# A change to a kernel

A Trainium2 kernel in raw Bass. Each change is traced through the code before it is run; then its result is given, and at the end why.

## The inputs

The reference program's inputs, by name, type and shape:

~~~text
x: float32 [2, 256, 256]
ctx_768: float32 [2, 4096, 192]
mask_BxS_bf1: bool [2, 256]
mask_BxS2_bf1: bool [2, 4096]
L0_xattn_Wq: float32 [256, 256]
L0_xattn_bq: float32 [256]
L0_xattn_Wk: float32 [192, 256]
L0_xattn_bk: float32 [256]
L0_xattn_Wv: float32 [192, 256]
L0_xattn_bv: float32 [256]
L0_xattn_Wo: float32 [256, 256]
L0_xattn_bo: float32 [256]
L0_attn_Uq: float32 [8, 32, 32]
L0_attn_Vq: float32 [8, 32, 32]
L0_attn_bq: float32 [8, 32]
L0_attn_Uk: float32 [8, 32, 32]
L0_attn_Vk: float32 [8, 32, 32]
L0_attn_bk: float32 [8, 32]
L0_attn_Uv: float32 [8, 32, 32]
L0_attn_Vv: float32 [8, 32, 32]
L0_attn_bv: float32 [8, 32]
L0_ffn_gate_w: float32 [16, 256]
L0_ffn_w1: float32 [16, 256, 128]
L0_ffn_w3: float32 [16, 256, 128]
L0_ffn_w2: float32 [16, 128, 256]
L1_xattn_Wq: float32 [256, 128]
L1_xattn_Wk: float32 [192, 128]
L1_xattn_Wv: float32 [192, 256]
L1_xattn_W_film_in: float32 [256, 512]
L1_xattn_b_film_in: float32 [512]
L1_xattn_W_film_out: float32 [256, 512]
L1_xattn_b_film_out: float32 [512]
L1_xattn_g_norm_in: float32 [256]
L1_xattn_b_norm_in: float32 [256]
L1_xattn_g_norm_out: float32 [256]
L1_xattn_b_norm_out: float32 [256]
L1_xattn_g_ffn: float32 [256]
L1_xattn_b_ffn: float32 [256]
L1_xattn_W1: float32 [256, 1024]
L1_xattn_b1: float32 [1024]
L1_xattn_W2: float32 [1024, 256]
L1_xattn_b2: float32 [256]
L1_xattn_log_dt: float32 [256]
L1_xattn_A_re: float32 [256, 64]
L1_xattn_A_im: float32 [256, 64]
L1_xattn_C_re: float32 [256, 64]
L1_xattn_C_im: float32 [256, 64]
L1_xattn_D_skip: float32 [256]
L1_xattn_mod_gate: float32 []
L1_attn_W_Q: float32 [8, 256, 32]
L1_attn_W_K: float32 [8, 256, 32]
L1_attn_W_V: float32 [8, 256, 32]
L1_attn_W_G: float32 [256, 256]
L1_attn_W_O: float32 [256, 256]
L1_attn_gn_weight: float32 [256]
L1_attn_gn_bias: float32 [256]
L1_ffn_W: float32 [32, 256, 256]
L1_ffn_b: float32 [32, 256]
L1_ffn_ids: int32 [8]
L1_ffn_weights: float32 [8]
~~~

## The kernel

This version passes the check below. Parts that the changes do not touch are left out, as marked.

~~~python
import math
import numpy as np
import concourse.bass as bass
from concourse import mybir
F32 = mybir.dt.float32
BF16 = mybir.dt.bfloat16
F32R = mybir.dt.float32r
I32 = mybir.dt.int32
U8 = mybir.dt.uint8
BYTES = {F32: 4, F32R: 4, BF16: 2, I32: 4, U8: 1}
ALU = mybir.AluOpType
ACT = mybir.ActivationFunctionType
AX = mybir.AxisListType
P = 128
# ... lines 15 to 17 left out
NB = 2
S = 256
# ... lines 20 to 34 left out
class Flag:
    def __init__(self, sem, base):
        self.sem, self.base, self.n = sem, base, 0
    def up(self, ins, by=1):
        self.n += by
        return ins.then_inc(self.sem, by)
    def at(self, n):
        return self.sem, self.base + n
# ... lines 43 to 45 left out
    def do(self, ins, flag=None):
        flag = flag or self.own
# ... lines 48 to 52 left out
    def then(self, ins, flag=None):
        self.do(ins, flag)
        self.wait()
def constants():
# ... lines 57 to 61 left out
    scale = base ** (pos / base_len)
# ... lines 63 to 66 left out
    for power in (1, -1):
        for f, s in ((np.cos, 1.0), (np.sin, sign)):
            t = np.repeat(f(angle) * scale ** power, 2, axis=0) * s
# ... lines 70 to 73 left out
def build(nc, ins, out):
# ... lines 75 to 78 left out
    def sb(name, shape, dt=F32):
        size = -(-math.prod(shape[1:]) * BYTES[dt] // 32) * 32
        spot[0] += size
        assert spot[0] <= END, (name, spot[0] - END)
        return nc.alloc_sbuf_tensor_at(name, shape, dt, offset=spot[0] - size)
    def phase_begins(at=None):
        marks.append(spot[0])
        spot[0] = spot[0] if at is None else at
        flags.append([])
    def phase_ends():
        nc.all_engine_barrier()
        spot[0] = marks.pop()
        idle.extend((f.sem, f.base + f.n) for f in flags.pop())
# ... lines 92 to 95 left out
    def flag(name):
        f = Flag(*idle.pop(0)) if idle else Flag(nc.alloc_semaphore(name), 0)
        flags[-1].append(f)
        return f
# ... lines 100 to 133 left out
        ident_made.up(pool.affine_select(out=ident[:, :], in_=ident[:, :], compare_op=ALU.not_equal, fill=1.0,
                                         base=0, pattern=[[-1, P]], channel_multiplier=1))
    run(start_pool, start_vector)
    def norm_stats(src):
        for i in range(NT):
            vec.do(dve.bn_stats(stats[:, i, :], src[:, i, :]))
# ... lines 140 to 144 left out
    def norm_apply(dst, src):
        dve.wait_ge(*ln_root.at(ln_var.n))
        vec.then(dve.reciprocal(rstd[:, :], rstd[:, :]))
        for i in range(NT):
            vec.do(dve.tensor_scalar(dst[:, i, :], src[:, i, :], mv[:, i, 0:1], rstd[:, i:i + 1],
                                     ALU.subtract, ALU.mult), ln_made)
    def norm_vector(dst, src):
        norm_stats(src)
        norm_apply(dst, src)
# ... lines 154 to 156 left out
    def turn_tensor(src, banks=(0, 1)):
        for kt in range(2):
            for i in range(NT):
                t = pe.transpose(bank[:, banks[kt], i * P:(i + 1) * P], src(i, kt), ident[:, :])
# ... lines 161 to 165 left out
    def project_tensor(srcT, w, bias, first_bank):
        for i in range(NT):
            for kt in range(2):
                t = pe.matmul(bank[:, first_bank + i, 0:D], srcT[:, kt, i * P:(i + 1) * P], w[:, kt, :],
                              start=(kt == 0), stop=(kt == 1 and bias is None))
            if bias is not None:
                t = pe.matmul(bank[:, first_bank + i, 0:D], ones[0:1, 0:P], bias, start=False, stop=True)
# ... lines 173 to 183 left out
    below = spot[0]
# ... lines 185 to 188 left out
    spot[0] = below
# ... lines 190 to 200 left out
    def s4_vector():
# ... lines 202 to 205 left out
        vec.then(dve.tensor_scalar(dt_n[:, :], dt_n[:, :], BIG, None, ALU.subtract))
# ... lines 207 to 220 left out
        for dst, src in zip(wch, (are, aim)):
            for t_ in range(2):
                wch_made.up(dve.tensor_scalar(dst[:, t_, :], src[:, t_, :], dt_p[:, t_:t_ + 1], 2.0 ** -HALVINGS,
# ... lines 224 to 230 left out
    def s4_tensor():
        pe.wait_ge(*wch_made.at(4))
        for k, src in enumerate(s4_src):
# ... lines 234 to 236 left out
            t = pe.transpose(bank[:, 7, k % 4 * P:(k % 4 + 1) * P], src[:, :, :].rearrange("p t n -> p (t n)"), ident[:, :])
            if k in (3, 5):
                s4_turned.up(t)
    def s4_scalar():
        for k, dst in enumerate(s4_dst):
# ... lines 242 to 244 left out
            s4T_made.up(act.copy(dst[:, :], bank[:, 7, k % 4 * P:(k % 4 + 1) * P]))
# ... lines 246 to 297 left out
    def load_key_parts(queue, p, a, q):
        cols = slice(q * 1024, (q + 1) * 1024)
# ... lines 300 to 315 left out
    def keys_sync():
# ... lines 317 to 321 left out
        for name, at, n in WEIGHTS:
# ... lines 323 to 339 left out
        for n in range(NBLK):
# ... lines 341 to 343 left out
            cols = slice(blk * BLK, (blk + 1) * BLK)
# ... lines 345 to 375 left out
    def keys_scalar():
# ... lines 377 to 379 left out
        act.preload_act_table(ACT.Identity)
# ... lines 381 to 394 left out
        def key_high(n, m):
# ... lines 396 to 398 left out
            if m < 2:
                kh_done.up(act.activation(kparts[n % 2][:, m, 0, :], bank[:, 2 + m, :], ACT.Identity, bias=bkc[:, m:m + 1]))
# ... lines 401 to 407 left out
        for n in range(NBLK):
# ... lines 409 to 422 left out
            if n == 8:
                act.preload_act_table(ACT.Exp)
# ... lines 425 to 444 left out
    def keys_vector():
        s4 = s4_vector()
        def split_weights():
            dve.wait_ge(*w_high.at(1))
            w_low.up(dve.tensor_tensor(w1l[:, :], wraw1[:, :], w1h[:, :], ALU.subtract))
            dve.wait_ge(*w_high.at(2))
            w_low.up(dve.tensor_tensor(w2l[0:DCM, :], wraw2[0:DCM, :], w2h[0:DCM, :], ALU.subtract))
        def split_turned(n):
            j = n % 2
            dve.wait_ge(*c_high.at(2 * n + 1))
            c_low.up(dve.tensor_tensor(cl[j][:, :], bank[:, 0, :], ch[j][:, :], ALU.subtract))
            dve.wait_ge(*c_high.at(2 * n + 2))
            c_low.up(dve.tensor_tensor(c2[j][DCM:P, :], bank[0:DCM, 1, :], c2[j][0:DCM, :], ALU.subtract))
        def query(mt):
# ... lines 459 to 465 left out
            q_split.up(dve.tensor_tensor(qparts[:, mt, 1, :], qf[:, :], qparts[:, mt, 0, :], ALU.subtract))
        def key_low(n, m):
            dve.wait_ge(*kh_done.at(3 * n + m + 1))
            if m < 2:
                kl_done.up(dve.scalar_tensor_tensor(kparts[n % 2][:, m, 1, :], bank[:, 2 + m, :], bkc[:, m:m + 1],
                                                    kparts[n % 2][:, m, 0, :], ALU.add, ALU.subtract))
            else:
                kl_done.up(dve.tensor_tensor(kparts[n % 2][:, m, 1, :], bank[:, 2 + m, :], kparts[n % 2][:, m, 0, :],
                                             ALU.subtract))
# ... lines 475 to 512 left out
    def keys_tensor():
# ... lines 514 to 554 left out
        def first_max(n, where):
# ... lines 556 to 567 left out
            for a in range(2):
                rows = slice(HALF_P * a, HALF_P * a + NROW)
# ... lines 570 to 645 left out
    st_made, p_made, pv_made, oT_copied, den_made, o_done = (flag(n) for n in (
        "st_made", "p_made", "pv_made", "oT_copied", "den_made", "o_done"))
# ... lines 648 to 667 left out
    def powers_pool():
        pool.wait_ge(*rabs_made.at(1))
        def ts(dst, src, a, b):
            gps.then(pool.tensor_scalar(dst, src, a, b, ALU.mult, ALU.add))
        def tt(dst, a, b, op):
            gps.then(pool.tensor_tensor(dst, a, b, op))
        def cmul(outr, outi, ar, ai, br, bi, u, v):
            tt(u, ar, br, ALU.mult)
            tt(v, ai, bi, ALU.mult)
            tt(outr, u, v, ALU.subtract)
# ... lines 678 to 702 left out
        def keep(dst, src):
            gps.then(pool.tensor_tensor(dst, src.rearrange("p (q g) -> p q g", q=4),
# ... lines 705 to 718 left out
        def extend(pw, m, cur):
            zb = [q[:, :].rearrange("p (q a g) -> p q a g", q=4, a=1).to_broadcast([P, 4, min(m, LA // 4), 32]) for q in zz[cur]]
            for lo in range(0, m, LA // 4):
                n = min(m, LA // 4)
                cmul(pw[0][:, :, m + lo:m + lo + n, :], pw[1][:, :, m + lo:m + lo + n, :],
                     pw[0][:, :, lo:lo + n, :], pw[1][:, :, lo:lo + n, :],
# ... lines 725 to 741 left out
        at = place[p, "rows"]
# ... lines 743 to 753 left out
    def add_rows(p):
        at = place[p, "rows"]
        rows = slice(0, HALF_P + MAX_ROW + 1)
# ... lines 757 to 761 left out
    def heads_sync():
# ... lines 763 to 783 left out
        swaps = [(n, c, lo) for n, w in enumerate((LA, LB)) for lo in range(0, 4 * w * 32, SWAP_COLS) for c in range(2)]
        def swap_out(at):
            for n, c, lo in swaps[2 * at:2 * at + 2]:
                halves_out.up(sp.dma_start(swap_d[n][c][:, lo:lo + SWAP_COLS], half_of((Ap, Bp)[n], c)[:, lo:lo + SWAP_COLS]), 16)
        def swap_in(at):
            for n, c, lo in swaps[2 * at:2 * at + 2]:
                halves_in.up(sp.dma_start(half_of((Ap, Bp)[n], c)[:, lo:lo + SWAP_COLS], swap_d[n][1 - c][:, lo:lo + SWAP_COLS]), 16)
# ... lines 791 to 803 left out
    def heads_tensor():
        def max_step(p, u):
# ... lines 806 to 814 left out
            for a in range(2):
                rows = slice(HALF_P * a, HALF_P * a + NROW)
# ... lines 817 to 840 left out
        def scores(p, j):
# ... lines 842 to 848 left out
            for c in range(2):
                k0 = (2 * j + c) * P
                for a in range(2):
                    rows = slice(HALF_P * a, HALF_P * a + NROW)
# ... lines 853 to 923 left out
    def heads_scalar():
        def exps(p, u):
# ... lines 926 to 929 left out
            p_made.up(act.activation(pT[:, at % 8, :], bank[:, 4 + (at + 1) % 3, :], ACT.Exp))
# ... lines 931 to 1008 left out
    HA, DA = 8, 32
# ... lines 1010 to 1051 left out
    def expert_low(e):
        j = e % WB
        pool.wait_ge(*wh_split.at(2 * e + 1))
        wl_split.up(pool.tensor_tensor(w13p[j][:, 1, :, :, :], w13[j][:, :, :, :], w13p[j][:, 0, :, :, :], ALU.subtract))
        pool.wait_ge(*wh_split.at(2 * e + 2))
        wl_split.up(pool.tensor_tensor(w2p[j][:, 1, :], w2e[j][:, :], w2p[j][:, 0, :], ALU.subtract))
    FILM_ROWS = (slice(0, P), slice(P, DC))
# ... lines 1059 to 1086 left out
        flag(n) for n in ("mA_zero", "pick_made", "sA_scored", "mA_made", "mA_turned", "mT_made", "sT_made", "pA_made",
                          "oA_made", "oA_divided", "oA_turned", "xA_added"))
# ... lines 1089 to 1120 left out
    def low_tensor():
# ... lines 1122 to 1127 left out
        for k, c in enumerate("qkv"):
            pe.wait_ge(*U_turned.at(k + 1))
            for m in range(2):
                for h in range(4):
                    r = slice(h * DA, (h + 1) * DA)
# ... lines 1133 to 1136 left out
        for m in range(2):
            pe.wait_ge(*xT_made.at(5 + m))
            for k in range(2):
                for h in range(4):
                    r = slice(h * DA, (h + 1) * DA)
# ... lines 1142 to 1144 left out
        for i in range(NT):
            for m in range(2):
                for h in range(4):
                    r, at = slice(h * DA, (h + 1) * DA), (2 * i + m) * DA
# ... lines 1149 to 1151 left out
        def scores(i):
# ... lines 1153 to 1160 left out
            for m in range(2):
                for h in range(4):
                    r = slice(h * DA, (h + 1) * DA)
# ... lines 1164 to 1171 left out
        def key_scores(u):
# ... lines 1173 to 1178 left out
            q = slice(b * S, (b + 1) * S)
            for kc in range(2):
                for h in (h0, h0 + 1):
                    r = slice(h * DA, (h + 1) * DA)
                    pe.matmul(bank[:, 4 + h, kc * S:(kc + 1) * S], qk["k"][r, m, b * S + kc * P:b * S + (kc + 1) * P],
                              qk["q"][r, m, q], start=True, stop=False)
                for h in (h0, h0 + 1):
                    r = slice(h * DA, (h + 1) * DA)
                    t = pe.matmul(bank[:, 4 + h, kc * S:(kc + 1) * S], pick[r, m, :], mT[r, q], start=False, stop=True)
            sT_made.up(t)
        def weigh(b, m):
# ... lines 1190 to 1195 left out
            for kc in range(2):
                for to, row in ((m, 0), (2 + m, 1)):
                    for h in range(4):
                        r = slice(h * DA, (h + 1) * DA)
# ... lines 1200 to 1238 left out
    def low_scalar():
# ... lines 1240 to 1246 left out
        for k in range(2):
            act.wait_ge(*low_up.at(2 + k + 1))
            if k == 0:
                act.wait_ge(*lowb_in.at(48))
                act.wait_ge(*lowq_scaled.at(1))
                qk_made[1].up(act.activation(qk["q"][:, 1, :], bank[:, 6, :], ACT.Identity, bias=lowb[:, 0, 1:2],
                                          scale=float(DA) ** -0.5))
            else:
                qk_made[1].up(act.activation(qk["k"][:, 1, :], bank[:, 7, :], ACT.Identity, bias=lowb[:, 1, 1:2]))
# ... lines 1256 to 1264 left out
        def exps(u):
# ... lines 1266 to 1269 left out
            pA_made.up(act.activation(pA[u % 4][:, :, :, :].rearrange("p h k q -> p (h k q)"),
                                      bank[:, at:at + 2, :].rearrange("p h n -> p (h n)"), ACT.Exp))
# ... lines 1272 to 1365 left out
        def up(e):
            b0 = 2 * (e % 3)
            pe.wait_ge(*wh_split.at(2 * e + 1))
            pe.wait_ge(*wl_split.at(2 * e + 1))
            if e >= 3:
                pe.wait_ge(*hid_done.at(e - 2))
            for k in range(2):
                for n, (wp, xp) in enumerate(PRODUCTS):
                    for kt in range(2):
                        t = pe.matmul(bank[:, b0 + k, :], w13p[e % WB][:, wp, k, kt, :], xTp[:, xp, kt, :],
                                      start=(n == 0 and kt == 0), stop=(n == 2 and kt == 1))
            gu_made.up(t)
# ... lines 1378 to 1403 left out
    def moe_scalar():
# ... lines 1405 to 1415 left out
        for i in range(NT):
            prob_made.up(act.activation(prob[:, i, 0:NE], lg[:, i, :], ACT.Exp, bias=nm[:, i:i + 1], accum_out=den[:, i:i + 1]))
# ... lines 1418 to 1435 left out
    def moe_vector():
        norm_vector(xn, x)
        for kt in range(2):
            dve.wait_ge(*xh_split.at(kt + 1))
            xl_split.up(dve.tensor_tensor(xTp[:, 1, kt, :], bank[:, kt, :], xTp[:, 0, kt, :], ALU.subtract))
# ... lines 1441 to 1456 left out
        for i in range(NT):
            vec.do(dve.match_replace(rest[:, i, :], best[:, i, :], prob[:, i, :], 0.0))
        vec.then(dve.tensor_reduce(den[:, :], best[:, :, 0:TOP], AX.X, ALU.add))
        vec.do(dve.reciprocal(den[:, :], den[:, :]))
        vec.then(dve.tensor_tensor(weight[:, :, :], prob[:, :, 0:NE], rest[:, :, 0:NE], ALU.subtract))
# ... lines 1462 to 1469 left out
        def low(e):
            dve.wait_ge(*hh_split.at(e + 1))
            hl_split.up(dve.tensor_tensor(hidp[e % 3][:, 1, :], hid[e % 2][:, :], hidp[e % 3][:, 0, :], ALU.subtract))
# ... lines 1473 to 1493 left out
    H1, D1, KTOP = 4, 32, 32
# ... lines 1495 to 1536 left out
    def load_keys1(b, h, k):
        cols = slice(k * 1024, (k + 1) * 1024)
        r = slice(b * P + h * D1, b * P + (h + 1) * D1)
        for s, part in enumerate((0, 1, 0)):
            k1_in[h][k].up(sp.dma_start(K1s[h][s * D1:(s + 1) * D1, cols].bitcast(F32), k1_parts_d[r, part, cols]), 16)
        k1_in[h][k].up(sp.dma_start(K1s[h][MASK_ROW:NROW1, cols].bitcast(F32), mask_d[b:b + 1, cols]), 16)
    kst = xn[:, 0:2, :].rearrange("p i d -> p (i d)").rearrange("p (t b g) -> p t b g", t=2, b=LB)
    K_made, K_copied, K_stored = flag("K_made"), flag("K_copied"), flag("K_stored")
    def copy_kernel(n, i0, i1, k_bank):
        act.wait_ge(*K_made.at(n + 1))
        K_copied.up(act.copy(kst[:, i0 // 32, :, i0 % 32:i0 % 32 + i1 - i0].rearrange("p b g -> p g b"),
                             bank[:, k_bank, i0 * LB:i1 * LB].rearrange("p (g b) -> p g b", b=LB)))
    def prep_sync():
        wq1_in.up(sp.dma_start(wq1[:, :, :], halves("L1_xattn_Wq")), 16)
        for k in range(4):
            load_keys1(0, 0, k)
        for k, n in enumerate(("g_norm_in", "b_norm_in")):
            norm_in_in.up(sp.dma_start(norm_in[:, k, :], row("L1_xattn_" + n).to_broadcast([P, D])), 16)
        for h in range(1, H1):
            for k in range(4):
                load_keys1(0, h, k)
        sp.wait_ge(*xh_made1.at(2))
        for k, a in enumerate((xt_, xh_)):
            x_kept.up(sp.dma_start(xkeep_d[k], a[:, :, :]), 16)
    def prep_pool():
        qone_made.up(pool.memset(qs1[MASK_ROW:NROW1, :, :].bitcast(F32), 1.0))
        pool.wait_ge(*wq1_in.at(16))
        pool.wait_ge(*qone_made.at(1))
        wq3_made.up(pool.tensor_scalar(wq3[:, :, :, :], wq1[:, :, :].rearrange("p k (h a d) -> p (k h) a d", h=H1, a=1)
                                       .to_broadcast([P, 2 * H1, 3, D1]), 1.0, 0.0, ALU.mult, ALU.add))
        pool.wait_ge(*norm_in_in.at(32))
        pool.wait_ge(*wq3_made.at(1))
        pool.wait_ge(*ln_made.at(4 * 5))
        xh_made1.up(pool.tensor_tensor(xh_[:, :, :], xh_[:, :, :], norm_in[:, 0:1, :].to_broadcast([P, NT, D]), ALU.mult))
        pool.wait_ge(*xh_made1.at(1))
        xh_made1.up(pool.tensor_tensor(xh_[:, :, :], xh_[:, :, :], norm_in[:, 1:2, :].to_broadcast([P, NT, D]), ALU.add))
    def prep_tensor():
        for n in range(IN_LOW, 8):
            m = kernel_piece(n, K_BANK)
        K_made.up(m)
        pe.wait_ge(*ln_made.at(4 * 4))
        turn_tensor(tokens_of(xt_))
        for n in range(8, IN_PREP):
            m = kernel_piece(n, K_BANK - 1)
        K_made.up(m)
        pe.wait_ge(*wq3_made.at(1))
        pe.wait_ge(*xT_made.at(10))
    def query_product(h):
        for kt in range(2):
            t = pe.matmul(bank[0:MASK_ROW, 4 + h, :], wq3[:, kt * H1 + h, :, :].rearrange("p a d -> p (a d)"), xT[:, kt, :],
                          start=(kt == 0), stop=(kt == 1))
        q1_made.up(t)
    def query_high(h):
        act.wait_ge(*q1_made.at(h + 1))
        q1_high.up(act.activation(qs1[0:MASK_ROW, h:NB * H1:H1, :], bank[0:MASK_ROW, 4 + h, :].rearrange("p (b s) -> p b s", b=NB),
                                  ACT.Identity, scale=1.0 / math.sqrt(D1)))
    def query_low(h):
        low = slice(2 * D1, MASK_ROW)
        dve.wait_ge(*q1_high.at(h + 1))
        q1_low.up(dve.scalar_tensor_tensor(qs1[low, h:NB * H1:H1, :], bank[low, 4 + h, :].rearrange("p (b s) -> p b s", b=NB),
                                           1.0 / math.sqrt(D1), qs1[low, h:NB * H1:H1, :], ALU.mult, ALU.subtract))
    def prep_scalar():
        norm_scalar(3)
        copy_kernel(0, 4 * IN_LOW, 32, K_BANK)
        turn_scalar(4)
        copy_kernel(1, 32, 4 * IN_PREP, K_BANK - 1)
        norm_scalar(4)
    def prep_vector():
        norm_vector(xt_, x)
        vec.wait()
        norm_vector(xh_, xt_)
    run(prep_sync, prep_pool, prep_vector, prep_scalar, prep_tensor)
    NG, NGQ = 40, 10
    edge = [g // NGQ * 1024 + g % NGQ * 1024 // NGQ for g in range(NG)] + [S2]
    NQ = 8
    NEX = 12
# ... lines 1613 to 1627 stand in the diff
    tmask = sb("tmask", [P, NT])
    assert spot[0] <= LATER, spot[0] - LATER
    spot[0] = LATER
    cn = [sb(f"cn{j}", [P, 4, DC]) for j in range(NCN)]
    total += [sb(f"total{i}", [P, S2]) for i in (1, 2)]
    aT = [xT[:, j, :].rearrange("p (c q) -> p c q", c=4) for j in range(2)]
    c0 = xn[:, :, 0:DC]
    ctxn_d = ins["ctx_768"].rearrange("b (c p) d -> b p c d", p=P)
# ... lines 1636 to 1648 stand in the diff
        return 3 * (t // H1) + t % H1
    LAST = NTL - 1
    LATE = NTL - 2
    def pieces_of(s, k):
        return ([("cut", s - 2, k)] * (2 <= s <= NTL) + [("new", s + 1, k)] * (s + 1 < NTL)
                + [("cut", LAST, k - 1)] * (s == NTL and k > 0))
    order = [("new", 0, k) for k in range(4)]
    for s in range(NTL + 1):
        for k in range(4):
            order += pieces_of(s, k)
    order += [("cut", LAST, 3)]
    nth = {what: at for at, what in enumerate(order)}
    quads = {}
    for grp in range(NGRP - 1):
        first = 4 * grp + 6
        spots = [(first + j // 2, j % 2 * 2) for j in range(NQ)]
        if grp == NGRP - 2:
            spots = [(first, 0), (first, 2)] + [(first + 1, k) for k in range(4)] + [(first + 2, k) for k in range(2)]
        for n, (s, k) in enumerate(spots):
            quads[4 * s + k] = (grp, n)
    MINUS_TURN, MARK_AT = 5, 3
    K_FIRST, K_LAST = 3, 3 + 15 - IN_PREP
    def best_sync():
        tm_in.up(sp.dma_start(tm8[:, :], ins["mask_BxS_bf1"].rearrange("b (t p) -> p (b t)", p=P)), 16)
        for t, g0 in enumerate((4 * IN_LOW, 0)):
            sp.wait_ge(*K_copied.at(2 * t + 1))
            for q in range(4):
                at = t * P + q * 32
                K_stored.up(sp.dma_start(K_rows[:, :, at + g0:at + 32], kst[32 * q:32 * q + LA, t, :, g0:32]), 16)
        def load_context(at):
            if at >= NCN:
                sp.wait_ge(*c0_made.at(at - NCN + 1))
            cn_in[at % NCN].up(sp.dma_start(cn[at % NCN][:, :, :],
                                            ctxn_d[at // (2 * NQ)][:, at % NQ * 4:at % NQ * 4 + 4, :]), 16)
        for at in range(NCN):
            load_context(at)
        def after_cut(t):
            sp.wait_ge(*s_made.at(nth["cut", t, 3] + 1))
        at = NCN
        for s in range(6, NTL + 1):
            if s < 6 + H1:
                for k in range(4):
                    sp.wait_ge(*s_made.at(nth["cut", s - 2, k] + 1))
                    load_keys1(1, s - 6, k)
            if s == NTL - 1:
                after_cut(LAST - 3)
                for k in range(4):
                    tabs_in.up(sp.dma_start(tabs[:, k, :, :], ins["dft"][k].rearrange("(t p) n -> p t n", p=P)), 16)
            if s == NTL:
                after_cut(LAST - 2)
                film_in.up(sp.dma_start(wvf1[:, :, :], wvf_d[0:P]), 16)
                film_in.up(sp.dma_start(wvf2[:, :, :], wvf_d[P:DC]), 16)
                for k, n in enumerate(("in", "out")):
                    film_in.up(sp.dma_start(gb[:, k, :], row("L1_xattn_b_film_" + n).to_broadcast([P, 2 * D])), 16)
                for k, n in enumerate(NAMES):
                    vecs_in.up(sp.dma_start(vecs[:, k, :], row("L1_xattn_" + n).to_broadcast([P, D])), 16)
            for k in range(4):
                if 4 * s + k in quads:
                    load_context(at)
                    at += 1
        after_cut(LAST - 1)
        sp.wait_ge(*x_kept.at(32))
        film_in.up(sp.dma_start(xh[:, :, :], xkeep_d[1]), 16)
        ff_in.up(sp.dma_start(W1[:, :, :], halves("L1_xattn_W1")), 16)
        after_cut(LAST)
        film_in.up(sp.dma_start(mgate[:, :], ins["L1_xattn_mod_gate"].rearrange("(a n) -> a n", a=1).to_broadcast([P, 1])), 16)
        sp.wait_ge(*K_stored.at(16 * 8))
        KT_in.up(sp.dma_start(KT[:, :, :], K_d.rearrange("(t p) d -> p t d", p=P)), 16)
        while at < NQ * NGRP:
            load_context(at)
            at += 1
        vecs_in.up(sp.dma_start(xt[:, :, :], xkeep_d[0]), 16)
# ... lines 1721 to 1724 left out
    def best_tensor():
        def piece(what, t, k):
            b, qt, h = t // 8, t // H1 % 2, t % H1
            at = nth[what, t, k]
            q = slice(qt * P, (qt + 1) * P)
# ... lines 1730 to 1734 left out
            else:
                if k < 3:
                    pe.wait_ge(*below_made.at(3 * t + k + 1))
                else:
                    pe.wait_ge(*last_below.at(t + 1))
            if at >= 3:
                pe.wait_ge(*s_taken.at(at - 2))
            for c in range(2):
                keys = slice((2 * k + c) * 512, (2 * k + c + 1) * 512)
                m = pe.matmul(bank[:, b0 + c, :], qs1[0:NROW1, b * H1 + h, q], K1s[h][0:NROW1, keys],
                              start=True, stop=(what == "new"))
                if what == "cut":
                    m = pe.matmul(bank[:, b0 + c, :], minus[:, :], below[:, keys], start=False, stop=True)
            s_made.up(m)
        def sum_over(t):
            pe.wait_ge(*over_made.at(t + 1))
            if t:
                pe.wait_ge(*over_in.at(t))
            pe.wait_ge(*aT_made.at(total_turned.n))
            over_summed.up(pe.matmul(bank[0:1, 6, 0:1], count[:, :], ones[:, 0:1], start=True, stop=True))
        def turn_quad(grp, n):
# ... lines 1756 to 1762 left out
            pe.wait_ge(*over_in.at(over_summed.n))
            for c in range(4):
                k0 = (4 * n + c) * P
                m = pe.transpose(bank[:, 6, c * P:(c + 1) * P], total[grp % 3][:, k0:k0 + P], ident[:, :])
            total_turned.up(m)
        def weigh_quad(grp, n):
            at = NQ * grp + n
            pe.wait_ge(*aT_made.at(at + 1))
            pe.wait_ge(*cn_in[at % NCN].at(16 * (at // NCN + 1)))
            if n == 0 and grp:
                pe.wait_ge(*c0_copied.at(grp))
            for c in range(4):
                m = pe.matmul(bank[:, 7, grp % 2 * 256:grp % 2 * 256 + DC], aT[at % 2][:, c, :], cn[at % NCN][:, c, :],
                              start=(n == 0 and c == 0), stop=(n == NQ - 1 and c == 3))
            c0_made.up(m)
        pe.wait_ge(*qone_made.at(1))
        query_product(0)
        query_product(1)
        piece("new", 0, 0)
        piece("new", 0, 1)
        pe.wait_ge(*K_copied.at(2))
        query_product(2)
        pe.wait_ge(*q1_low.at(2))
        piece("new", 0, 2)
        piece("new", 0, 3)
        query_product(3)
        for g in range(4 * (NTL + 1)):
            s, k = g // 4, g % 4
            if g == 2 * 4:
                pe.wait_ge(*minus_made.at(1))
            if g == K_LAST + 1:
                pe.wait_ge(*K_copied.at(3))
            sums_now = s > 0 and k == (s < NTL)
            for what in pieces_of(s, k):
                if sums_now and what[0] == "new":
                    if s == 1:
                        pe.wait_ge(*q1_low.at(H1))
                    sum_over(s - 1)
                    sums_now = False
                piece(*what)
            if sums_now:
                sum_over(s - 1)
            if K_FIRST <= g <= K_LAST:
                if g == K_FIRST:
                    pe.wait_ge(*q1_low.at(H1))
                m = kernel_piece(IN_PREP + g - K_FIRST, K_BANK)
                if g == K_LAST:
                    K_made.up(m)
            if g - 1 in quads:
                weigh_quad(*quads[g - 1])
            if g in quads and g - 1 in quads:
                turn_quad(*quads[g])
            if g + 1 in quads and g not in quads:
                turn_quad(*quads[g + 1])
        piece("cut", LAST, 3)
        for n in range(NQ):
            turn_quad(NGRP - 1, n)
            if n:
                weigh_quad(NGRP - 1, n - 1)
        weigh_quad(NGRP - 1, NQ - 1)
        for i in range(NT):
            pe.wait_ge(*c0_copied.at(i + 1))
            for k, (lo, n) in enumerate(((0, P), (P, DCM))):
                m = pe.transpose(bank[0:n, 4 + k, i * P:(i + 1) * P], c0[:, i, lo:lo + n], ident[:, :])
                if i == NT - 1:
                    c0_turned.up(m)
    def best_scalar():
        def copy_scores(t, k):
            at = nth["new", t, k]
            b0 = 2 * (at % 3)
            act.wait_ge(*s_made.at(at + 1))
            if t % H1 == 0 and t >= 3 * H1:
                act.wait_ge(*total_turned.at(NQ * (t // H1 - 2)))
            if t == 3:
                act.wait_ge(*x_kept.at(32))
# ... lines 1838 to 1846 stand in the diff
            lsum_made.up(act.activation(lsum[:, j:j + 1], ssum[:, j:j + 1], ACT.Ln, scale=float(H1)))
        def exp_bias(t):
            j = t % 2
# ... lines 1850 to 1856 stand in the diff
            below_made.up(act.activation(below[:, part], home(t)[:, part], ACT.Relu, bias=steep_thr[:, t % 2:t % 2 + 1],
                                         scale=steep[:, t % 2:t % 2 + 1]), n)
        def exps(t, k):
            at = nth["cut", t, k]
            b0 = 2 * (at % 3)
            if k == 0:
                act.wait_ge(*ebias_made.at(t + 1))
            act.wait_ge(*s_made.at(at + 1))
            s_taken.up(act.activation(home(t)[:, k * 1024:(k + 1) * 1024], bank[:, b0:b0 + 2, :].rearrange("p c n -> p (c n)"),
                                      ACT.Exp, bias=ebias[:, t % 2:t % 2 + 1]))
        def copy_quad(grp, n):
            at = NQ * grp + n
            act.wait_ge(*total_turned.at(at + 1))
            if at >= 2:
                act.wait_ge(*c0_made.at(at - 1))
            aT_made.up(act.copy(xT[:, at % 2, :], bank[:, 6, :]))
        act.preload_act_table_set("natural_log_exp_and_others")
        query_high(0)
        query_high(1)
        copy_scores(0, 0)
        copy_scores(0, 1)
        query_high(2)
        copy_scores(0, 2)
        copy_scores(0, 3)
        query_high(3)
        for s in range(NTL + 1):
            for k in range(4):
                if 4 * s + k in quads:
                    copy_quad(*quads[4 * s + k])
                for what, t, piece in pieces_of(s, k):
                    if what == "new":
                        copy_scores(t, piece)
                    else:
                        exps(t, piece)
                if 4 * s + k == MINUS_TURN:
                    minus_made.up(act.activation(minus[:, :], identb[:, :], ACT.Identity, scale=-DEEP))
# ... lines 1893 to 1898 stand in the diff
                        sum_best(s - 1)
                    if k == 2:
                        log_sum(s - 1)
# ... lines 1902 to 1907 stand in the diff
                        sum_best(s - 1)
                        log_sum(s - 1)
                        exp_bias(s - 1)
        exps(LAST, 3)
        for n in range(NQ):
            copy_quad(NGRP - 1, n)
        for k, n in enumerate((P, DCM)):
            act.wait_ge(*c0_turned.at(k + 1))
            c0T_made.up(act.copy(c0T[k][:, :], bank[0:n, 4 + k, :]))
    def best_vector():
        def candidates(t, k):
            dve.wait_ge(*s_taken.at(nth["new", t, k] + 1))
            if t and k == 0:
                dve.wait_ge(*over_made.at(t))
# ... lines 1922 to 1944 stand in the diff
            over_in.up(dve.tensor_copy(over_i[t % 2][:, :], bank[0:1, 6, 0:1]))
# ... lines 1946 to 1965 stand in the diff
            if t == LATE:
                dve.wait_ge(*added.at(4 * nth_added(t - 1) - 3 + k))
            else:
                dve.wait_ge(*late_added.at(k + 1))
            late_added.up(dve.tensor_tensor(total[(NGRP - 1) % 3][:, part], total[(NGRP - 1) % 3][:, part], home(t)[:, part], ALU.add))
        def copy_c0(grp):
            dve.wait_ge(*c0_made.at(NQ * (grp + 1)))
            if grp == 0:
                dve.wait_ge(*tmask_made.at(1))
                dve.wait_ge(*K_stored.at(16 * 8))
            c0_copied.up(dve.tensor_scalar(c0[:, grp, :], bank[:, 7, grp % 2 * 256:grp % 2 * 256 + DC], tmask[:, grp:grp + 1],
                                           None, ALU.mult))
        query_low(0)
        query_low(1)
        for s in range(NTL + 1):
            for k in range(4):
                if s == 1 and k == 0:
                    over_to_sbuf(0)
                    settle(0)
                if s < NTL:
                    candidates(s, k)
                if s == 0 and k % 2:
                    query_low(2 + k // 2)
                if k == (s < NTL) and 2 <= s <= NTL:
                    over_to_sbuf(s - 1)
                    settle(s - 1)
            if s < NTL:
                rounds(s)
            if s == 1:
                dve.wait_ge(*tm_in.at(16))
                tmask_made.up(dve.tensor_copy(tmask[:, :], tm8[:, :]))
            if s >= 9 and (s - 9) % H1 == 0:
                copy_c0((s - 9) // H1)
        for t in (LATE, LAST):
            for k in range(4):
                add_late(t, k)
                if (t, k) == (LAST, 0):
                    copy_c0(NGRP - 2)
# ... lines 2004 to 2024 stand in the diff
                    mark_last(t + 1)
                continue
            acc = total[t // H1 % 3]
            for k in range(4):
                if k == MARK_AT:
                    mark_last(t + 1)
                part = slice(k * 1024, (k + 1) * 1024)
                pool.wait_ge(*s_taken.at(nth["cut", t, k] + 1))
                if added.n >= 4:
                    pool.wait_ge(*added.at(added.n - 3))
                added.up(pool.tensor_tensor(acc[:, part], acc[:, part], home(t)[:, part], ALU.add))
    run(best_sync, best_pool, best_vector, best_scalar, best_tensor)
    phase_ends()
    HR, DR = 8, 32
    KA = 8
    phase_begins(END - 53 * 1024)
    wr_ = {c: sb(f"wr_{c}", [P, 2, D]) for c in "QKVGO"}
    rtab = sb("rtab", [P, 4, 2, S])
    rmask = sb("rmask", [P, 3, P])
    gnv = sb("gnv", [P, 2, D])
    ids = sb("ids", [1, KA], I32)
    wts = sb("wts", [P, KA])
    wsel = sb("wsel", [P, KA, 2, D])
    bsel = sb("bsel", [P, KA, D])
    wmix = sb("wmix", [P, 2, D])
    bmix = sb("bmix", [P, D])
    ret_in, rmask_one, rmask_made = (flag(n) for n in ("ret_in", "rmask_one", "rmask_made"))
    ids_in, wsel_in, mixed = flag("ids_in"), flag("wsel_in"), flag("mixed")
    NRET = 6 + 2 + 4 + 2
    def ret_load_sync():
        ids_in.up(sp.dma_start(ids[:, :], row("L1_ffn_ids")), 16)
        ids_in.up(sp.dma_start(wts[:, :], row("L1_ffn_weights").to_broadcast([P, KA])), 16)
        for c in "QKV":
            for k in range(2):
                ret_in.up(sp.dma_start(wr_[c][:, k, :].rearrange("p (h e) -> p h e", h=HR),
                                       ins["L1_attn_W_" + c][:, k * P:(k + 1) * P, :].rearrange("h p e -> p h e")), 16)
        sp.wait_ge(*ids_in.at(32))
        for k in range(KA):
            a = sp.value_load(ids[0:1, k:k + 1], min_val=0, max_val=31)
            wsel_in.up(sp.dma_start(wsel[:, k, :, :], ins["L1_ffn_W"][bass.ds(a, 1), :, :]
                                    .rearrange("a (t p) d -> p (a t) d", p=P)), 16)
            wsel_in.up(sp.dma_start(bsel[:, k, :], ins["L1_ffn_b"][bass.ds(a, 1), :].to_broadcast([P, D])), 16)
        for c in "GO":
            ret_in.up(sp.dma_start(wr_[c][:, :, :], halves("L1_attn_W_" + c)), 16)
        for k in range(4):
            ret_in.up(sp.dma_start(rtab[:, k, :, :], ins["rotary"][k].rearrange("(t p) n -> p t n", p=P)), 16)
        for k, n in enumerate(("weight", "bias")):
            ret_in.up(sp.dma_start(gnv[:, k, :], row("L1_attn_gn_" + n).to_broadcast([P, D])), 16)
    def ret_load_pool():
        rmask_one.up(pool.memset(rmask[:, :, :], 1.0))
        pool.wait_ge(*rmask_one.at(1))
        for k in (0, 2):
            rmask_made.up(pool.affine_select(out=rmask[:, k, :], in_=rmask[:, k, :], compare_op=ALU.is_ge, fill=0.0, base=0,
                                             pattern=[[1, P]], channel_multiplier=-1))
            pool.wait_ge(*rmask_made.at(rmask_made.n))
        pool.wait_ge(*ret_in.at(16 * NRET))
    def mix_vector():
        wm = wmix[:, :, :].rearrange("p t d -> p (t d)")
        dve.wait_ge(*wsel_in.at(16 * 2 * KA))
        vec.do(dve.tensor_scalar(wm, wsel[:, 0, :, :].rearrange("p t d -> p (t d)"), wts[:, 0:1], None, ALU.mult))
        vec.then(dve.tensor_scalar(bmix[:, :], bsel[:, 0, :], wts[:, 0:1], None, ALU.mult))
        for k in range(1, KA):
            vec.do(dve.scalar_tensor_tensor(wm, wsel[:, k, :, :].rearrange("p t d -> p (t d)"), wts[:, k:k + 1], wm,
                                            ALU.mult, ALU.add))
            vec.then(dve.scalar_tensor_tensor(bmix[:, :], bsel[:, k, :], wts[:, k:k + 1], bmix[:, :], ALU.mult, ALU.add),
                     mixed if k == KA - 1 else None)
    phase_begins(ahead_top)
    Kf = sb("Kf", [P, 2, 2, D])
    Kf_made, Kf_copied = flag("Kf_made"), flag("Kf_copied")
    mod = sb("mod", [P, 2, NT, 2 * D])
    Yf = sb("Yf", [P, 2, 2, NB, D])
# ... lines 2096 to 2154 left out
        def up(m):
            if m >= 2:
                pe.wait_ge(*ffh_made.at(m - 1))
            for kt in range(2):
                t = pe.matmul(bank[:, 2 + m % 2, :], W1g[:, kt, m * P:(m + 1) * P], xT[:, kt, :], start=(kt == 0), stop=(kt == 1))
            ff_up.up(t)
# ... lines 2161 to 2169 left out
    def film_scalar():
# ... lines 2171 to 2177 left out
        for m in range(MT):
            act.wait_ge(*ff_up.at(m + 1))
            ffh_made.up(act.activation(ffh[:, m, :], bank[:, 2 + m % 2, :], ACT.Gelu, bias=b1g[:, m:m + 1]))
        norm_scalar(6)
    def film_vector():
# ... lines 2183 to 2203 left out
        for ft in range(2):
# ... lines 2205 to 2215 left out
            vec.do(dve.tensor_tensor(Yf[:, 0, ft, :, :], Yf[:, 0, ft, :, :], tmpf[:, 0, :, :], ALU.subtract), Yf_made)
# ... lines 2217 to 2278 left out
    def ret_pool():
# ... lines 2280 to 2282 left out
        for b in range(NB):
            pool.wait_ge(*g_done.at(b + 1))
            for k, dst in enumerate((gnw, gnb)):
                gn_made.up(pool.tensor_tensor(dst[:, 2 * b:2 * b + 2, :], gr[:, 2 * b:2 * b + 2, :],
                                              gnv[:, k:k + 1, :].to_broadcast([P, 2, D]), ALU.mult))
                pool.wait_ge(*gn_made.at(2 * b + k + 1))
    def ret_tensor():
# ... lines 2290 to 2301 left out
        def project_pair(c, b, done):
# ... lines 2303 to 2306 left out
            done.up(t)
        for b in range(NB):
            project_pair("V", b, v_made)
        def scores(n):
# ... lines 2311 to 2313 left out
            for lo, w, at in ((0, 2 * P, 0), (P, P, 2 * P)):
                for h in range(4):
                    r = slice(h * DR, (h + 1) * DR)
                    t = pe.matmul(bank[:, h, at:at + w], qkr["K"][r, m, b * S + lo:b * S + lo + P],
                                  qkr["Q"][r, m, b * S + lo:b * S + lo + w], start=True, stop=True)
            r_scored.up(t)
        def weigh(n):
# ... lines 2321 to 2324 left out
            for lo, kt, c in ((0, 0, slice(0, 2)), (P, 1, slice(2, 3))):
                for h in range(4):
                    cols = slice((4 * m + h) * DR, (4 * m + h + 1) * DR)
                    t = pe.matmul(bank[h * DR:(h + 1) * DR, 4 + n % 2, lo:S], vr[:, b * 2 + kt, cols],
# ... lines 2329 to 2337 left out
        def turn_batch(src, b, to_bank, done):
            for kt in range(2):
                for t_ in range(2):
                    t = pe.transpose(bank[:, to_bank, (2 * kt + t_) * P:(2 * kt + t_ + 1) * P], src(2 * b + t_, kt), ident[:, :])
            done.up(t)
        def project_batch(w, b, done):
            for i in (2 * b, 2 * b + 1):
                for kt in range(2):
                    t = pe.matmul(bank[:, 4 + i, 0:D], xT[:, kt, i * P:(i + 1) * P], w[:, kt, :], start=(kt == 0), stop=(kt == 1))
                done.up(t)
# ... lines 2348 to 2375 left out
    def ret_scalar():
# ... lines 2377 to 2399 left out
        def copy_batch(b, from_bank, turned_, done):
            act.wait_ge(*turned_.at(b + 1))
            done.up(act.copy(xT[:, :, b * S:(b + 1) * S], bank[:, from_bank, :].rearrange("p (k n) -> p k n", k=2)))
# ... lines 2403 to 2419 left out
    def ret_vector():
# ... lines 2421 to 2425 left out
        for k, (c, m) in enumerate(ROTATED):
            dve.wait_ge(*rot_made.at(k + 1))
            ctab, stab = (rtab[:, 2 * (c == "K") + half, m:m + 1, :].to_broadcast([P, NB, S]) for half in range(2))
            turned_q, raw, part = (a.rearrange("p (b s) -> p b s", b=NB) for a in (qkr[c][:, m, :], bank[:, 2 + k, :], rtmp[:, :]))
            vec.do(dve.tensor_tensor(part, raw, stab, ALU.mult))
# ... lines 2431 to 2457 left out
        for b in range(NB):
# ... lines 2459 to 2472 left out
            for i in tiles:
                vec.do(dve.tensor_scalar(xn[:, i, :], x[:, i, :], mv[:, i, 0:1], rstd[:, i:i + 1], ALU.subtract, ALU.mult), n_made)
# ... lines 2475 to 2503 left out
~~~

## The check

Each version is built for the chip and then run in the instruction-level simulator with its race detector on. The run must end, and the outputs must be finite and agree with the reference within bounds. A version can fail by a data race, a semaphore race, a deadlock, NaN or inf, wrong values, a read of memory that it has not written, or a refusal by the build. The simulator fills memory that was never written with NaN and refuses most reads of bytes that still belong to an earlier tile. The race detector takes semaphore waits and drains, with what follows from them, as order. Queue order serves between TensorE's matmuls and transposes, except in the row-tile case below; on another engine it does not order a compute instruction's write after an earlier compute instruction's read, whatever the distance. It also counts as data races, when nothing orders them, two engines on one PSUM bank and 32-partition quadrant, reads included; two matmuls from different row tiles of one tiling mode into one bank and quadrant; and two Pool instructions in which different Q7 cores both read or both write the same 16 partitions, the cores being counted from each operand's start partition. A wait on an engine's compute instruction covers its earlier compute instructions. Most reads of SBUF or PSUM bytes last written under another tensor's name are refused, padding included.

## Change 1, to the kernel above

~~~diff
--- before.py
+++ after.py
@@ -1613,15 +1613,15 @@
     NCN = 4
     LOW, LOW_EDGE, FAR = -3e38, -2e38, 2.0 ** 60
     STEEP, DEEP = 2.0 ** 36, 2.0 ** 60
-    NCAND = 7
+    LOOKED = (3, 4, 5, 7)
     below = sb("below", [P, S2], BF16)
     minus = sb("minus", [P, P], BF16)
-    cand = sb("cand", [P, NG, 8])
-    cleft = sb("cleft", [P, NG * 8])
-    top = [sb(f"top{j}", [P, KTOP]) for j in range(2)]
+    tops = sb("tops", [P, KTOP + NG * 8 + KTOP])
+    cand = tops[:, KTOP:KTOP + NG * 8].rearrange("p (g k) -> p g k", k=8)
+    unused = sb("unused", [P, KTOP - 8 + NG * 8])
     count, steep = sb("count", [P, 1]), sb("steep", [P, 2])
     over_i = [sb(f"over_i{j}", [1, 1], I32) for j in range(2)]
-    ntop, steep_thr, rim = sb("ntop", [P, 2]), sb("steep_thr", [P, 2]), sb("rim", [P, 2, 2])
+    ntop, steep_thr = sb("ntop", [P, 2]), sb("steep_thr", [P, 2])
     etop = sb("etop", [P, KTOP])
     ssum, lsum, ebias = (sb(n, [P, 2]) for n in ("ssum", "lsum", "ebias"))
     tm8 = sb("tm8", [P, NT], U8)
@@ -1636,13 +1636,23 @@
     flagged = dve.alloc_register("flagged")
     minus_made = flag("minus_made")
     cn_in = [flag(f"cn_in{j}") for j in range(NCN)]
-    s_made, s_taken, sel, over_made, over_summed, over_in, exact, picked = (flag(n) for n in (
-        "s_made", "s_taken", "sel", "over_made", "over_summed", "over_in", "exact", "picked"))
+    s_made, s_taken, sel, over_made, over_summed, over_in, exact, ntop_made = (flag(n) for n in (
+        "s_made", "s_taken", "sel", "over_made", "over_summed", "over_in", "exact", "ntop_made"))
     lsum_made, ebias_made, added, below_made, steep_usual, e_summed = (flag(n) for n in (
         "lsum_made", "ebias_made", "added", "below_made", "steep_usual", "e_summed"))
     late_added, last_below = flag("late_added"), flag("last_below")
     total_turned, aT_made, c0_made, c0_copied, tm_in, tmask_made, c0_turned, c0T_made = (flag(n) for n in (
         "total_turned", "aT_made", "c0_made", "c0_copied", "tm_in", "tmask_made", "c0_turned", "c0T_made"))
+    def top_of(t, r=None):
+        at = t % 2 * (KTOP + NG * 8)
+        if r is None:
+            return tops[:, at:at + KTOP]
+        at += 8 * (r if t % 2 else (r + 1) % 4)
+        return tops[:, at:at + 8]
+    def first_of(t):
+        return top_of(t, 0)[:, 0:1]
+    def last_of(t):
+        return top_of(t, 3)[:, 7:8]
     def home(t):
         return total[t // H1 % 3] if t % H1 == 0 else work[(3 * (t // H1) + t % H1 - 1) % 3]
     def nth_added(t):
@@ -1838,9 +1848,15 @@
             if t % H1 and nth_added(t) > 3:
                 act.wait_ge(*added.at(4 * (nth_added(t) - 4) + k + 1))
             s_taken.up(act.copy(home(t)[:, k * 1024:(k + 1) * 1024], bank[:, b0:b0 + 2, :].rearrange("p c n -> p (c n)")))
+        def negate_top(t):
+            act.wait_ge(*exact.at(NEX * (t + 1)))
+            if t >= 2:
+                act.wait_ge(*ebias_made.at(t - 1))
+            ntop_made.up(act.activation(ntop[:, t % 2:t % 2 + 1], first_of(t), ACT.Identity, scale=-1.0))
         def sum_best(t):
             j = t % 2
-            e_summed.up(act.activation(etop[:, :], top[j][:, :], ACT.Exp, bias=ntop[:, j:j + 1], accum_out=ssum[:, j:j + 1]))
+            act.wait_ge(*ntop_made.at(t + 1))
+            e_summed.up(act.activation(etop[:, :], top_of(t), ACT.Exp, bias=ntop[:, j:j + 1], accum_out=ssum[:, j:j + 1]))
         def log_sum(t):
             j = t % 2
             act.wait_ge(*e_summed.at(t + 1))
@@ -1850,7 +1866,7 @@
             act.wait_ge(*lsum_made.at(t + 1))
             ebias_made.up(act.activation(ebias[:, j:j + 1], lsum[:, j:j + 1], ACT.Identity, bias=ntop[:, j:j + 1], scale=-1.0))
         def mark_below(t, k, n):
-            act.wait_ge(*picked.at(t + 1))
+            act.wait_ge(*exact.at(NEX * (t + 1)))
             if t:
                 act.wait_ge(*s_made.at(nth["cut", t - 1, k + n - 1] + 1))
             part = slice(k * 1024, (k + n) * 1024)
@@ -1893,6 +1909,8 @@
                 if 4 * s + k == K_LAST:
                     copy_kernel(2, 4 * IN_PREP, 64, K_BANK)
                 if 1 <= s < NTL:
+                    if k == 1:
+                        negate_top(s - 1)
                     if k % 2:
                         mark_below(s - 1, k - 1, 2 if k == 1 else 1)
                     if k == 1:
@@ -1902,6 +1920,8 @@
                     if k == 3:
                         exp_bias(s - 1)
                 if s == NTL:
+                    if k == 0:
+                        negate_top(s - 1)
                     if k < 3:
                         mark_below(s - 1, k, 1)
                     if k == 0:
@@ -1922,23 +1942,22 @@
             for g in range(NGQ * k, NGQ * (k + 1)):
                 m = dve.max(cand[:, g, :], home(t)[:, edge[g]:edge[g + 1]])
             sel.up(m)
-        def take8(dst, src, left, done):
+        def take8(dst, src, done):
             dve.wait_ge(*done.at(done.n))
             done.up(dve.max(dst, src))
             dve.wait_ge(*done.at(done.n))
-            done.up(dve.match_replace(left, dst, src, LOW))
+            done.up(dve.match_replace(src, dst, src, LOW))
         def rounds(t):
-            j = t % 2
             if t >= 2:
                 dve.wait_ge(*ebias_made.at(t - 1))
-            left = cleft[:, 0:NG * NCAND].rearrange("p (g k) -> p g k", k=NCAND)
-            take8(top[j][:, 0:8], cand[:, :, 0:NCAND], left, sel)
-            for k in range(1, KTOP // 8 - 1):
-                take8(top[j][:, 8 * k:8 * k + 8], left, left, sel)
+                dve.wait_ge(*last_below.at(t - 1))
+            for r in range(3):
+                take8(top_of(t, r), cand[:, :, 0:LOOKED[r]], sel)
             dve.wait_ge(*sel.at(sel.n))
-            sel.up(dve.max(top[j][:, KTOP - 8:KTOP], left))
+            sel.up(dve.max(top_of(t, 3), cand[:, :, 0:LOOKED[3]]))
             dve.wait_ge(*sel.at(sel.n))
-            over_made.up(dve.tensor_scalar(cleft[:, :], cand[:, :, :].rearrange("p g k -> p (g k)"), top[j][:, KTOP - 1:KTOP], None,
+            lo = KTOP if t % 2 else 8
+            over_made.up(dve.tensor_scalar(unused[:, :], tops[:, lo:lo + KTOP - 8 + NG * 8], last_of(t), None,
                                            ALU.is_ge, ALU.add, accum_out=count[:, :]))
         def over_to_sbuf(t):
             dve.wait_ge(*over_summed.at(t + 1))
@@ -1946,20 +1965,21 @@
         def settle(t):
             j = t % 2
             dve.wait_ge(*over_in.at(t + 1))
-            dve.wait_ge(*steep_usual.at(2 * max(t + 1, 2)))
+            dve.wait_ge(*steep_usual.at(max(t + 1, 2)))
             dve.reg_load(flagged, over_i[j][0:1, 0:1])
+            part = slice(3 * 1024, 4 * 1024)
             with dve.If_ne(flagged, P * KTOP):
-                for k in range(KTOP // 8):
-                    take8(top[j][:, 8 * k:8 * k + 8], home(t)[:, :], home(t)[:, :], exact)
-                exact.up(dve.memset(rim[:, 0, j:j + 1], LOW_EDGE))
-                exact.up(dve.memset(rim[:, 1, j:j + 1], 0.0))
+                for r in range(4):
+                    take8(top_of(t, r), home(t)[:, :], exact)
+                dve.wait_ge(*exact.at(exact.n))
+                exact.up(dve.tensor_scalar(home(t)[:, part], home(t)[:, part], LOW_EDGE, 0.5, ALU.is_lt, ALU.subtract))
+                dve.wait_ge(*exact.at(exact.n))
+                exact.up(dve.tensor_scalar(home(t)[:, part], home(t)[:, part], -LOW_EDGE, None, ALU.mult))
                 exact.up(dve.memset(steep[:, j:j + 1], 1.0))
                 exact.up(dve.memset(steep_thr[:, j:j + 1], FAR))
             with dve.If_eq(flagged, P * KTOP):
-                dve.tensor_scalar(steep_thr[:, j:j + 1], top[j][:, KTOP - 1:KTOP], STEEP, None, ALU.mult).then_inc(exact.sem, 1)
-                dve.tensor_scalar(rim[:, 0, j:j + 1], top[j][:, KTOP - 1:KTOP], 1.0, None, ALU.mult).then_inc(exact.sem, NEX - 1)
+                dve.tensor_scalar(steep_thr[:, j:j + 1], last_of(t), STEEP, None, ALU.mult).then_inc(exact.sem, NEX)
             dve.wait_ge(*exact.at(NEX * (t + 1)))
-            picked.up(dve.tensor_scalar(ntop[:, j:j + 1], top[j][:, 0:1], -1.0, None, ALU.mult))
         def add_late(t, k):
             part = slice(k * 1024, (k + 1) * 1024)
             dve.wait_ge(*s_taken.at(nth["cut", t, k] + 1))
@@ -2004,21 +2024,18 @@
         copy_c0(NGRP - 1)
     def best_pool():
         for j in range(2):
-            steep_usual.up(pool.memset(rim[:, 1, j:j + 1], 1.0))
             steep_usual.up(pool.memset(steep[:, j:j + 1], -STEEP))
         def mark_last(t):
-            j, part = t % 2, slice(3 * 1024, 4 * 1024)
-            pool.wait_ge(*picked.at(t + 1))
+            part = slice(3 * 1024, 4 * 1024)
+            pool.wait_ge(*exact.at(NEX * (t + 1)))
             if t:
                 pool.wait_ge(*s_made.at(nth["cut", t - 1, 3] + 1))
-            last_below.up(pool.tensor_scalar(below[:, part], home(t)[:, part], rim[:, 0, j:j + 1], rim[:, 1, j:j + 1],
-                                             ALU.is_lt, ALU.is_equal))
+            last_below.up(pool.tensor_scalar(below[:, part], home(t)[:, part], last_of(t), None, ALU.is_lt))
         mark_last(0)
         for t in range(NTL):
             pool.wait_ge(*below_made.at(3 * (t + 1)))
             if t < LATE:
                 pool.wait_ge(*last_below.at(t + 1))
-                steep_usual.up(pool.memset(rim[:, 1, t % 2:t % 2 + 1], 1.0))
                 steep_usual.up(pool.memset(steep[:, t % 2:t % 2 + 1], -STEEP))
             if t % H1 == 0 or t >= LATE:
                 if t < LAST:
~~~

### Trace

1. The diff by hunk.
 - Buffers: `cand`, `cleft`, `top[0..1]` and `rim` go. `tops` [P, 384], `cand` as a view of columns 32:352, and `unused` [P, 344] come. `NCAND` becomes `LOOKED = (3, 4, 5, 7)`.
 - Flags and helpers: `picked` becomes `ntop_made`; `top_of`, `first_of`, `last_of` are new.
 - ACT: `negate_top` writes `ntop`; `sum_best` waits for it; `mark_below` waits on `exact`; calls are added at k == 1 and, for s == NTL, k == 0.
 - DVE: `take8` replaces in place, `rounds` gains a `last_below` wait, the count reads one `tops` range, and `settle` changes its wait, exact branch and increments.
 - Pool: the `rim` memsets go; `mark_last` compares with `last_of`.

2. Layout. Even t has base 0 and r maps to `(r + 1) % 4`: r0 is 8:16, r1 16:24, r2 24:32, r3 0:8. Odd t has base 352: r0 352:360 up to r3 376:384. `first_of` is column 8 or 352, `last_of` column 7 or 383. The count reads `lo` = 8, columns 8:352, for even t: r0..r2 plus all of `cand`. For odd t it reads 32:376: `cand` plus r0..r2. Each is 344 wide, the width of `unused`. At t = 0 every column of 8:352 has been written by `candidates` or the three rounds, so no unwritten byte is read; at t = 1 the same holds for 32:376.

3. Does the count still mean 32? Taken values leave `cand` as LOW, and 24 of them sit in r0..r2. `last_of` is the 8th largest left in seven-deep `cand`, so at least 8 left there reach it. With no ties or missed values the sum is 24 + 8 = 32. A group's eighth value at or above the threshold makes 33. A shallow look that took too small a value makes the count fall below 32. Could a low row cancel a high one in the sum over partitions? For r2 to take a value under the threshold, about four of 40 groups must fill five places and still hold larger sixth and seventh values. That is remote for ordinary scores, and it is the only numeric weakness. The largest value is the first of some group, so r0's first column is the row maximum.

4. `take8` in place: `match_replace(src, dst, src, LOW)` on `cand[:, :, 0:3]`, then 4, then 5 deep. The waits `dve.wait_ge(*done.at(done.n))` stand before the max and before the replacement, and another stands before r3 and before the count. The passing version already replaced in place on `left`, a three-dimensional view. The next `candidates` at k == 0 waits `over_made.at(t)`, so no new maximum lands in `cand` under the count, and `unused` is not written twice unordered.

5. Reuse of a `tops` slot at t = 2: columns 0:32 are read for t = 0 by `negate_top` and `sum_best` (ACT), by `mark_last` (Pool) and by DVE. `ebias_made.at(1)` follows ACT's readers, since exp_bias waits `lsum_made`, which follows `e_summed`. `last_below.at(1)` is `mark_last(0)`. At t = 15, `last_below.at(14)` is `mark_last(13)`. The count for odd t−1 reads 32:376, disjoint from 0:32; the even count reads 8:352, disjoint from 352:384. Every reader is covered.

6. Can the new DVE wait deadlock? `rounds(t)` needs `mark_last(t-2)`. For an ordinary head Pool calls it in loop t−3 at k == `MARK_AT`, after cut pieces (t−3, 0..2) are taken, and it waits for cut (t−3, 3) on TensorE. Those pieces run in iteration s = t−1. For t = 5: cut (2, 3) stands in `order` ahead of new (5, 3), and `candidates(5, 3)` needs the latter before rounds(5) anyway. `mark_last(3)` needs exact 48, reached by settle(3) in DVE iteration 4. No link returns to rounds(5), so there is no cycle.

7. `exact` counts. The If_ne branch: four `take8` at 2 each make 8, two tensor_scalars 10, two memsets 12. The If_eq branch gives NEX = 12 in one increment. After t = 0 the value is 12 on either path and after t = 15 it is 192. All increments come from DVE and a full wait closes each settle, so ACT's and Pool's waits at 12(t + 1) need everything in the branch.

8. Exact branch values. The selected elements are −3e38; `is_lt LOW_EDGE` gives 1, minus 0.5 is 0.5, times 2e38 is 1e38. Others reach −1e38. `mark_last`'s `is_lt last_of` then gives 0 and 1, as intended. Only columns 3072:4096 change; `mark_below` reads the first three parts, and `exps` later overwrites the fourth. Both tensor_scalars have a wait ahead.

9. `steep_usual`: two initial increments, then one per loop t < LATE. The memset for t−2 brings the value to t + 1. settle(2) waits 3, from loop 0; settle(15) waits 16, from loop 13, provided LATE is 14. `max(t + 1, 2)` covers t = 0 and 1. That memset follows `below_made`, so ACT has read `steep` and `steep_thr` before DVE rewrites them.

10. `ntop`: `negate_top(t)` waits exact and, from t = 2, `ebias_made.at(t - 1)`, which covers the old readers. `sum_best` waits `ntop_made.at(t + 1)`; exp_bias follows through `lsum_made`. ACT calls negate at (s, 1) just where `mark_below` already waited on the same settle, and at (NTL, 0) likewise. Negating is exact in fp32, and Identity is already used here with a scale.

11. Pool operands: `last_of` is an SBUF fp32 [P, 1] view, a legal pointer scalar, and `below` receives 0 or 1 in bf16. Removing `rim` leaves no printed reader. Space: old 1280 + 1280 + 256 + 32 = 2848 bytes, new 1536 + 1376 = 2912, growth 64 bytes. `LATER` is defined on lines left out, so its margin cannot be formed.

12. Forecast. The riskiest new access is the rewriting of a `tops` slot while Pool may read `last_of`; `dve.wait_ge(*last_below.at(t - 1))` closes it. What remains is the remote cancellation of counts and 64 bytes against an unseen limit. The version is expected to pass.

Verdict before the run: it passes the check (chance of passing: 86 in 100).

### Result

The version passed the check. It also gave the right result on a Trainium2 chip.

## Why change 1 passed

A near version failed with a data race:

~~~text
RaceCondition: Single-core race (core 0)
WRITE(tops_10661) without proper synchronization with prior op READ(tops_10661) which is Pool instruction #304, but this WRITE is only synchronized with Pool instructions through #303.
Prior Instruction I-10862 :  PL TensorScalarPtr wait:S[o_done]>=28 out=[dt.bfloat16@below_10659_set+3072:[[4096, 128], [1, 1024]]] in=[dt.float32@total0_10414_set+3072:[[4096, 128], [1, 1024]], dt.float32@tops_10661_set+7:[[384, 128], [1, 1]]] op0=AluOpType.is_lt reverse0=False op1=AluOpType.bypass reverse1=False apply_transpose=False is_tensor_scalar_addr=False is_scalar_tensor_tensor=False is_tensor_tensor_scan=False negate_second_output=False  update:S[key_in11]++1
[cut]
~~~

From that version to this one:

~~~diff
--- before.py
+++ after.py
@@ -1951,4 +1951,5 @@
             if t >= 2:
                 dve.wait_ge(*ebias_made.at(t - 1))
+                dve.wait_ge(*last_below.at(t - 1))
             for r in range(3):
                 take8(top_of(t, r), cand[:, :, 0:LOOKED[r]], sel)
~~~

The easiest place to break was the reuse of a `tops` slot. `last_of(t)` for even t is column 7, and `rounds(t + 2)` rewrites columns 0:8 with `dve.max(top_of(t, 3), ...)`. Its readers are DVE, ACT and Pool. `dve.wait_ge(*ebias_made.at(t - 1))` covers ACT through `negate_top`, `sum_best` and `exp_bias`, but not Pool, whose `mark_last` now reads `last_of(t)`. `dve.wait_ge(*last_below.at(t - 1))` covers that reader.

The near version lacks exactly this line. Its message names the Pool read, instruction #304: `is_lt` with `tops_10661_set+7` as scalar, `below` as output and `total0` as input. `total0` with +7, and a wait of 28 that fits `exact` at 12 above a base of 16, point to `mark_last(0)`. The writer is not named; likely it is the last maximum of `rounds(2)`, ordered after Pool only through #303. The rule comes from the check's text and this message: a write needs a wait that covers an earlier read on another engine.

The new wait closes no cycle: `mark_last(3)` needs `exact` 48 from `settle(3)`, which DVE issues before `rounds(5)`.

The trace in hindsight. The forecast was right. Step 5 decided it: it named `mark_last(0)` as the reader behind `last_below.at(1)`, the very read in the near version's message. 

Recounted: the 344-wide ranges 8:352 and 32:376, a rise of `exact` by 12 on either branch (twelve increments of 1, or one of 12), 192 after sixteen heads, `steep_usual` 16 for `settle(15)`, and 2848 against 2912 bytes. Step 11 rested on the left-out definition of `LATER`; the result settles that the 64 bytes fit. Step 3's cancellation of counts was left open as remote; the pass and the chip run show only that the values used came out right, and other inputs are not run.

To carry over. When a change makes another engine read a double-buffered slot directly instead of a copy, check that the slot's next writer waits for that engine's read, besides the readers already waited for.
